# A change to a kernel

A Trainium2 kernel in raw Bass. Each change is traced through the code before it is run; then its result is given, and at the end why.

## The kernel

This version passes the check below. Parts that the changes do not touch are left out, as marked.

~~~python
from contextlib import ExitStack
import numpy as np
import concourse.bass as bass
from concourse import mybir
F32 = mybir.dt.float32
F32R = mybir.dt.float32r
BF16 = mybir.dt.bfloat16
I32 = mybir.dt.int32
U32 = mybir.dt.uint32
ALU = mybir.AluOpType
ACT = mybir.ActivationFunctionType
AX = mybir.AxisListType
P = 128
T = 4096
BATCH = 4
SEQ = T // BATCH
CH = 512
NCH = T // CH
EPS = 1e-5
LN_EXP = "natural_log_exp_and_others"
# ... lines 21 to 41 left out
        for lo in range(0, rows.shape[0], step):
# ... lines 43 to 45 left out
def mamba_front(nc, io, keep):
    XN, U, DT, G, XT = keep["XN"], keep["U"], keep["DT"], keep["G"], keep["XT"]
    with ExitStack() as ctx:
        sb = lambda n, s, d=F32: ctx.enter_context(nc.sbuf_tensor("a_" + n, s, d))
        sem = lambda n: ctx.enter_context(nc.semaphore(n))
        bank = lambda n: ctx.enter_context(nc.psum_tensor(n, [P, CH], F32))
# ... lines 52 to 56 left out
        L = sb("L", [P, 2, 2, CH])
# ... lines 58 to 69 left out
        eps, one, ident, selw = keep["eps"], keep["one"], keep["ident"], keep["selw"]
# ... lines 71 to 74 left out
        s_w = sem("a_weights")
# ... lines 76 to 98 left out
        s_l = sem("a_ln_dt")
# ... lines 100 to 111 left out
        def _(sp):
            for b in range(BATCH):
                cols = slice(b * SEQ, (b + 1) * SEQ)
# ... lines 115 to 220 left out
        def _(dve):
# ... lines 222 to 228 left out
            def conv(b, h):
# ... lines 230 to 232 left out
                for k in range(TAPS):
                    for c in range(2):
# ... lines 235 to 238 left out
                        else:
                            dve.wait_ge(s_tap, i * (2 * TAPS - 2) + 2 * (k - 1) + c + 1)
                            ins = nc.vector.scalar_tensor_tensor(out=out, in0=src, scalar=conv_w[:, c, k:k + 1],
# ... lines 242 to 321 left out
def mamba_scan(nc, io, keep):
# ... lines 323 to 327 left out
    with ExitStack() as ctx:
        sb = lambda n, s, d=F32: ctx.enter_context(nc.sbuf_tensor("s_" + n, s, d))
        sem = lambda n: ctx.enter_context(nc.semaphore(n))
        bank = lambda n: ctx.enter_context(nc.psum_tensor(n, [P, CH], F32))
        sel = sb("sel", [P, 2 * NST, P], F32R)
        ident, selw = keep["ident"], keep["selw"]
# ... lines 334 to 347 left out
        ps_y = [bank(f"ps_y{c}") for c in range(2)]
        s_w = sem("s_weights")
# ... lines 350 to 365 left out
        s_m, s_mc, s_mi = sem("s_b_spread_early"), sem("s_b_copied"), sem("s_input_by_pool")
# ... lines 367 to 554 left out
def mamba_back(nc, io, keep):
    XN, U, XT, X1 = keep["XN"], keep["U"], keep["XT"], keep["X1"]
    ones, ident, eps = keep["ones"], keep["ident"], keep["eps"]
    with ExitStack() as ctx:
        sb = lambda n, s, d=F32: ctx.enter_context(nc.sbuf_tensor("k_" + n, s, d))
        def sem(n):
            keep["used_too"].append(ctx.enter_context(nc.semaphore("k_" + n)))
            return keep["used_too"][-1]
        banks = lambda n: [ctx.enter_context(nc.psum_tensor(f"k_{n}{k}", [P, CH], F32)) for k in range(2)]
        z_w, out_w, norm_w = keep["back_w"]
        s_w = keep["s_kw"]
# ... lines 566 to 573 left out
        s_z, s_sz, s_g, s_ce, s_o, s_t, s_sq, s_m = (sem(n) for n in (
# ... lines 575 to 589 left out
        def _(act):
# ... lines 591 to 597 left out
            def squares(i, k):
                act.wait_ge(s_t, i + 1)
                if i >= 2:
                    act.wait_ge(s_m, i - 1)
                nc.scalar.activation(SQ[:, k, :], chunk(X1, i), ACT.Square).then_inc(s_sq, 1)
            def inv_rms(i, k):
                act.wait_ge(s_m, i + 1)
# ... lines 605 to 623 left out
        def _(dve):
            nc.vector.tensor_tensor(centre[:], ident[:], ones[:], ALU.subtract).then_inc(s_ce, 1)
# ... lines 626 to 629 left out
            dve.wait_ge(s_w, 48)
# ... lines 631 to 645 left out
        def _(pe):
            pe.wait_ge(s_w, 48)
# ... lines 648 to 661 left out
            def mean_square(i, k):
# ... lines 663 to 665 left out
                nc.tensor.matmul(ps_m[k][:], ones[:], SQ[:, k, :], start=True, stop=True).then_inc(s_m, 1)
# ... lines 667 to 679 left out
        sb = lambda n, s, d=F32: ctx.enter_context(nc.sbuf_tensor("m_" + n, s, d))
# ... lines 681 to 687 left out
NT = T // P
PER = CH // P
E0 = 8
HID = 512
HM = HID // P
BIG = 1e30
GROUPS = ((0, 8), (8, 24), (24, 32))
NGR = len(GROUPS)
GBLK = [2 * (hi - lo) + E0 - 1 for lo, hi in GROUPS]
KMAX = max(hi - lo for lo, hi in GROUPS)
QUADS = [(g, j, min(PER, GBLK[g] - j)) for g in range(NGR) for j in range(0, GBLK[g], PER)]
NQ = len(QUADS)
FIRSTB = [sum(n for _, _, n in QUADS[:q]) for q in range(NQ + 1)]
NBLK = FIRSTB[NQ]
QOF = [q for q in range(NQ) for _ in range(QUADS[q][2])]
GQ = [[q for q in range(NQ) if QUADS[q][0] == g] for g in range(NGR)]
GOF = [next(g for g, (lo, hi) in enumerate(GROUPS) if lo <= t < hi) for t in range(NT)]
# ... lines 705 to 711 stand in the diff
    return ap.unsqueeze(2).broadcast_to([ap.shape[0], ap.shape[1], n])
def row_wide(ap, n):
    return ap.unsqueeze(1).broadcast_to([ap.shape[0], n, ap.shape[1]])
def turns(q, ring):
    return q // ring + 1
def projection_weights(keep):
    flat = keep["over"][:].rearrange("p t e -> p (t e)")
    return [flat[:, j * P:(j + 1) * P] for j in range(3)], flat[:, 3 * P:3 * P + 2], flat[:, 4 * P:5 * P]
def ffn(nc, io, keep):
    X1, X2, X2t, ident = keep["X1"], keep["X2"], keep["X2t"], keep["ident"]
    xs, s_xz = keep["xs"], keep["s_xz"]
    ys = [nc.dram_tensor(f"expert_rows_out{g}", [GBLK[g] * P, P], F32).ap() for g in range(NGR)]
    with ExitStack() as ctx:
        sb = lambda n, s, d=F32: ctx.enter_context(nc.sbuf_tensor("f_" + n, s, d))
        def sem(n):
            keep["used_too"].append(ctx.enter_context(nc.semaphore("f_" + n)))
            return keep["used_too"][-1]
        bank = lambda n: ctx.enter_context(nc.psum_tensor("f_" + n, [P, CH], F32))
        ACC = X2t
        X1t = sb("X1t", [P, NT, P])
        gate_w = sb("gate_w", [P, E0])
        sh_w = sb("sh_w", [P, P])
        sh_b = sb("sh_b", [P, P])
        b2big = sb("b2big", [P, NT // 2, P])
        gamma = sb("gamma", [P, P])
        beta = sb("beta", [P, P])
        L = sb("L", [P, NT, E0])
# ... lines 739 to 745 stand in the diff
        comb = sb("comb", [P, NT, E0])
        combT = sb("combT", [P, 2, P])
# ... lines 748 to 766 stand in the diff
        ended = sb("ended", [1, NBLK, E0])
        eidf = sb("eidf", [1, NBLK])
        eid = sb("eid", [1, NBLK], I32)
# ... lines 770 to 774 left out
        HT = sb("HT", [P, RH, HM, P])
        YB = sb("YB", [P, RY, PER, P])
        YG = sb("YG", [P, RG, 2, P])
        stats = sb("stats", [P, NT, 6])
# ... lines 779 to 784 stand in the diff
        s_w, s_b2, s_z, s_k, s_lg, s_sh, s_tr = (sem(n) for n in (
# ... lines 786 to 793 stand in the diff
        s_ys = [sem(f"rows_stored{r}") for r in range(RY)]
        s_g = keep["s_gathered"]
        s_xt, s_xc, s_h, s_ht, s_y, s_yc = (sem(n) for n in (
            "rows_turned", "rows_copied", "hidden", "hidden_gelu", "expert_out", "out_copied"))
        s_add, s_ln, s_v, s_sq, s_fin, s_x2, s_x2c = (sem(n) for n in (
            "rows_added", "norm", "variance", "root", "x2_token_major", "x2_transposed", "x2_copied"))
# ... lines 800 to 805 stand in the diff
                (gate_w[:], io["gate_w"]), (sh_w[:], io["sh_w"]),
                (sh_b[:], io["sh_b"].rearrange("(a n) -> a n", a=1).broadcast_to([P, P])),
                (gamma[:], io["gamma"].rearrange("(a n) -> a n", a=1).broadcast_to([P, P])),
                (beta[:], io["beta"].rearrange("(a n) -> a n", a=1).broadcast_to([P, P])),
            ):
                sp.dma_start(dst, src).then_inc(s_w, 16)
# ... lines 812 to 814 left out
            for t in range(NT // 2):
                sp.dma_start(b2big[t * E0:(t + 1) * E0, t, :], io["b2"]).then_inc(s_b2, 16)
            def rows_in(q):
                g, j, n = QUADS[q]
                if j == 0:
                    sp.wait_ge(s_sc[g], 16 * 2 * (GROUPS[g][1] - GROUPS[g][0]))
                if q >= RXS:
                    sp.wait_ge(s_xt, q - RXS + 1)
                sp.dma_start(XS[:, q % RXS, 0:n, :], xs[g][j * P:(j + n) * P, :].rearrange("(a p) n -> p a n", p=P)).then_inc(s_xl[q % RXS], 16)
            def weights(k):
# ... lines 825 to 830 stand in the diff
            sp.wait_ge(s_ei, 1)
            for k in range(RW):
# ... lines 833 to 835 left out
            for q in range(NQ):
                for k in range(max(FIRSTB[q], RW), FIRSTB[q + 1]):
# ... lines 838 to 841 left out
            for dst, src in (
                [(w[j], io[n]) for j, n in enumerate(("Wq", "Wk", "Wv"))]
                + [(bias[:, j:j + 1], io[n].rearrange("h (k a) -> (h k) a", a=1)) for j, n in enumerate(("bq", "bk"))]
# ... lines 845 to 848 left out
        def _(pool):
            nc.gpsimd.iota(iota_i[:], pattern=[[0, NT], [1, E0]], base=0, channel_multiplier=0).then_inc(s_k, 1)
            nc.gpsimd.memset(trif[:], 0.0).then_inc(s_k, 1)
# ... lines 852 to 862 stand in the diff
            nc.gpsimd.memset(b2big[:], 0.0).then_inc(s_z, 1)
            pool.wait_ge(s_xz, filled(keep, s_xz))
# ... lines 865 to 871 stand in the diff
                                                in_=X1t[:, t, :], in_offset=None, bounds_check=GBLK[g] * P - 1,
                                                oob_is_err=False).then_inc(s_sc[g], 16)
            def gather(g):
                lo, hi = GROUPS[g]
                for r in range(RY):
                    done = [q for q in range(GQ[g][-1] + 1) if q % RY == r]
                    pool.wait_ge(s_ys[r], 16 * len(done))
                for t in range(lo, hi):
                    if t >= RG:
                        pool.wait_ge(s_add, 2 * PER * ((t - RG) // PER + 1))
                    for r in range(2):
                        pool.indirect_dma_start(out=YG[:, t % RG, r, :], out_offset=None, in_=ys[g],
                                                in_offset=bass.IndirectOffsetOnAxis(ap=idx_s[:, r, t:t + 1].bitcast(U32), axis=0),
                                                bounds_check=GBLK[g] * P - 1, oob_is_err=False).then_inc(s_g[t % RG], 16)
# ... lines 886 to 888 left out
            scatter(2)
            gather(1)
# ... lines 891 to 907 stand in the diff
                if k >= RH:
                    act.wait_ge(s_y, k - RH + 1)
                for m in range(HM):
                    nc.scalar.activation(HT[:, k % RH, m, :], ps_h[k % RH][:, m * P:(m + 1) * P], ACT.Gelu,
                                         bias=b1[:, k % RW, m:m + 1]).then_inc(s_ht, 1)
            def rows_out(q):
                g, j, n = QUADS[q]
# ... lines 915 to 917 left out
            def root(g, nth):
                act.wait_ge(s_v, 2 * g + nth)
                part = rstd[:, GROUPS[g][0]:GROUPS[g][1]]
                nc.scalar.activation(part, part, ACT.Sqrt).then_inc(s_sq, 1)
# ... lines 922 to 932 left out
            for i in range(NCH):
                act.wait_ge(s_x2, i + 1)
                nc.scalar.activation(chunk(X2, i), ps_t[i % 2][:], ACT.Copy).then_inc(s_x2c, 1)
        @block.vector
        def _(dve):
            n = 0
            def link(ins):
                nonlocal n
                n += 1
                ins.then_inc(s_rt, 1)
                dve.wait_ge(s_rt, n)
            def also(ins):
# ... lines 945 to 1019 stand in the diff
                if q >= 2:
                    dve.wait_ge(s_h, FIRSTB[q - 1])
                cols = QUADS[q][2] * P
                nc.vector.tensor_copy(XT[:, q % 2, 0:cols], ps_t[q % 2][:, 0:cols]).then_inc(s_xc, 1)
            def out_copy(q):
                dve.wait_ge(s_y, FIRSTB[q + 1])
                if q >= RY:
                    dve.wait_ge(s_ys[q % RY], 16 * turns(q - RY, RY))
                cols = QUADS[q][2] * P
                nc.vector.tensor_copy(YB[:, q % RY].rearrange("p a n -> p (a n)")[:, 0:cols], ps_y[q % 2][:, 0:cols]).then_inc(s_yc, 1)
# ... lines 1030 to 1039 left out
            def variance(g, done):
                part = slice(*GROUPS[g])
                dve.wait_ge(s_ln, done)
                nc.vector.tensor_scalar(rstd[:, part], mv[:, part, 1], EPS, None, ALU.add).then_inc(s_v, 1)
            def inverse(g, nth):
                part = slice(*GROUPS[g])
                dve.wait_ge(s_sq, 2 * g + nth)
                dve.wait_ge(s_ln, mark(nc.vector.reciprocal(rstd[:, part], rstd[:, part])))
            def combine(i):
                tiles = range(i * PER, (i + 1) * PER)
                g = GOF[i * PER]
                part = slice(i * PER, (i + 1) * PER)
                dve.wait_ge(s_sc[g], 16 * 2 * (GROUPS[g][1] - GROUPS[g][0]))
                mark(nc.vector.tensor_tensor(X1t[:, part, :], X1t[:, part, :], row_wide(beta[:], PER), ALU.add))
                if i == 0:
                    dve.wait_ge(s_a0, NCH)
# ... lines 1056 to 1068 left out
            def residual(g):
                tiles = range(*GROUPS[g])
# ... lines 1071 to 1082 left out
                variance(g, aggregate(tiles, at))
            def normalise(g):
                inverse(g, 2)
                for t in range(*GROUPS[g]):
                    nc.vector.tensor_scalar(ACC[:, t, :], ACC[:, t, :], mv[:, t, 0:1], rstd[:, t:t + 1],
                                            ALU.subtract, ALU.mult).then_inc(s_fin, 1)
            rows_copy(0)
# ... lines 1090 to 1095 stand in the diff
                    variance(0, combine(1))
                elif q == BESIDE + 2:
                    residual(0)
                elif q == BESIDE + 3:
                    normalise(0)
                elif q == NQ - 1:
# ... lines 1102 to 1109 left out
            residual(2)
            normalise(2)
        @block.tensor
# ... lines 1113 to 1148 stand in the diff
                    pe.wait_ge(s_xc, q - 1)
                for a in range(QUADS[q][2]):
                    mm = nc.tensor.transpose(ps_t[q % 2][:, a * P:(a + 1) * P], XS[:, q % RXS, a, :], ident[:])
                mm.then_inc(s_xt, 1)
            def up(k):
                q = QOF[k]
                a = k - FIRSTB[q]
                pe.wait_ge(s_xc, q + 1)
                pe.wait_ge(s_ew[k % RW], 32 * turns(k, RW))
                if k >= RH:
                    pe.wait_ge(s_ht, HM * (k - RH + 1))
                for m in range(HM):
                    mm = nc.tensor.matmul(ps_h[k % RH][:, m * P:(m + 1) * P], w1[:, k % RW, m * P:(m + 1) * P], XT[:, q % 2, a * P:(a + 1) * P],
                                          start=True, stop=True)
                mm.then_inc(s_h, 1)
            def down(k):
                q = QOF[k]
                a = k - FIRSTB[q]
# ... lines 1167 to 1173 stand in the diff
                for m in range(HM):
                    mm = nc.tensor.matmul(ps_y[q % 2][:, a * P:(a + 1) * P], HT[:, k % RH, m, :], w2_e[:, m * P:(m + 1) * P],
                                          start=m == 0, stop=m == HM - 1)
                mm.then_inc(s_y, 1)
            pe.wait_ge(s_ix, 1)
            turn(0)
            expert = {}
            pe.wait_ge(s_ei, 1)
# ... lines 1182 to 1187 stand in the diff
            up_and_turn(0)
            up_and_turn(1)
            for k in range(NBLK):
# ... lines 1191 to 1196 stand in the diff
                if i >= 2:
                    pe.wait_ge(s_x2c, i - 1)
                for t in range(PER):
                    mm = nc.tensor.transpose(ps_t[i % 2][:, t * P:(t + 1) * P], ACC[:, i * PER + t, :], ident[:])
# ... lines 1201 to 1221 left out
RP = 4
# ... lines 1223 to 1225 left out
TOPK = 4
CAP = P
SLOTS = E1 * CAP
# ... lines 1229 to 1239 left out
def attn_project(nc, io, keep, dram):
    X2, Vt, Q, K = keep["X2"], keep["Vt"], keep["Q"], keep["K"]
    with ExitStack() as ctx:
        sb = lambda n, s, d=F32: ctx.enter_context(nc.sbuf_tensor("p_" + n, s, d))
        sem = lambda n: ctx.enter_context(nc.semaphore("p_" + n))
        bank = lambda n: ctx.enter_context(nc.psum_tensor("p_" + n, [P, CH], F32))
# ... lines 1246 to 1252 left out
        s_w = keep["s_pw"]
# ... lines 1254 to 1259 left out
        def _(sp):
# ... lines 1261 to 1268 left out
            for k in range(RQ):
                sp.wait_ge(s_d[k], 16 * 2 * PARTS * NCH // RQ)
# ... lines 1271 to 1284 left out
        def _(act):
            act.wait_ge(s_w, 16 * 6)
# ... lines 1287 to 1306 left out
        def _(dve):
            dve.wait_ge(s_w, 16 * 6)
            def third(i, k):
                for x in range(2):
                    dve.wait_ge(s_p1, i * 2 + x + 1)
                    nc.vector.tensor_tensor(parts[:, i % RQ, x, 2, :], rest[:, k, x, :], parts[:, i % RQ, x, 1, :], ALU.subtract).then_inc(s_p2, 1)
# ... lines 1313 to 1339 left out
GE = 4
NGE = E1 // GE
QTR = NT // BATCH
BEYOND = 1 << 17
IDS, PRB, DST = P, P + TOPK, P + 2 * TOPK
ROW = P + 3 * TOPK
# ... lines 1346 to 1393 left out
def attend_and_route(nc, io, keep, dram, slots):
    Vt, CX, ident, Q, K, s_ld = keep["Vt"], keep["CX"], keep["ident"], keep["Q"], keep["K"], keep["s_ld"]
    X, XM, ex, oh, w2 = keep["X2t"], keep["XM"], keep["over"], keep["oh"], keep["w2"]
    with ExitStack() as ctx:
        sb = lambda n, s, d=F32: ctx.enter_context(nc.sbuf_tensor("t_" + n, s, d))
        sem = lambda n: ctx.enter_context(nc.semaphore("t_" + n))
        bank = lambda n, m=1: ctx.enter_context(nc.psum_tensor("t_" + n, [P, m * CH], F32))
        VG = sb("VG", [P, 2, QT, GH * VW])
        PT = sb("PT", [P, RP, GH, CH])
# ... lines 1403 to 1420 left out
        top = sb("top", [P, QTR, 8])
        idx = sb("idx", [P, QTR, 8], U32)
# ... lines 1423 to 1425 left out
        iota = sb("iota", [P, QTR, E1])
# ... lines 1427 to 1431 left out
        M = sb("M", [P, QTR, E1], BF16)
        tri = sb("tri", [P, P], BF16)
        ones = sb("ones", [P, P], BF16)
        base = sb("base", [P, QTR + 1, E1])
        pos = sb("pos", [P, QTR, E1])
        posj = sb("posj", [P, TOPK, QTR])
        slot = sb("slot", [P, TOPK, QTR])
        past_cap = sb("past_cap", [P, TOPK, QTR])
        idx_s = sb("idx_s", [P, TOPK, NT], I32)
# ... lines 1441 to 1443 left out
        s_m, s_mb = sem("mask_f32"), sem("mask")
# ... lines 1445 to 1447 left out
        s_st, s_exp, s_mk, s_pv, s_vg = (sem(n) for n in ("scores2", "exped", "masked", "context", "v_group"))
        s_ev = sem("context_copied")
        s_dr, s_mq = sem("reciprocal"), sem("max_chain")
        s_zb = keep["s_zb"]
        s_w, s_zw, s_c0, s_bo = (sem(n) for n in ("route_weights", "w2_zeroed", "consts", "bias_added"))
        s_r, s_ln, s_v, s_sq, s_n = (sem(n) for n in ("residual", "norm", "variance", "sqrt", "normed"))
        s_rt, s_if, s_nt, s_e, s_pr, s_rm, s_x, s_sc = (sem(n) for n in (
# ... lines 1455 to 1492 left out
        def _(pool):
# ... lines 1494 to 1541 left out
            for gi in range(TG):
                for n, (c, kt, r) in enumerate(BLOCKS):
# ... lines 1544 to 1550 left out
                    if kt >= c * PER:
                        pool.wait_ge(s_exp, pair_use(gi, n) + 2 + AHEAD)
                        part = PT[:, n % RP, :, 0:P]
# ... lines 1554 to 1572 left out
        def _(act):
# ... lines 1574 to 1581 left out
            def turned(q, k):
                for p in range(2):
                    act.wait_ge(s_st, turn_use(q, k) + p + 1)
                    if k:
                        act.wait_ge(s_p1, route_use(q, "out", p) + 1)
                    elif q:
                        act.wait_ge(s_p1, route_use(q - 1, "logits") + 1)
                    nc.scalar.activation(CXT[:, p, :], ps_s[p][:, 0:CH], ACT.Copy).then_inc(s_exp, 1)
# ... lines 1590 to 1594 left out
            def route_exp(q, lo, hi):
                act.wait_ge(s_e, 2 * unit(q, lo) + 2)
                tiles = slice(q * QTR + lo, q * QTR + hi)
# ... lines 1598 to 1625 left out
        def _(dve):
# ... lines 1627 to 1654 left out
            def divide(gi, c, use):
# ... lines 1656 to 1664 left out
                for t in range(PER):
                    ins = nc.vector.tensor_tensor(out[:, t], src[:, t, :, 0:DK], den[:, c, t].unsqueeze(2).broadcast_to([P, GH, DK]), ALU.mult)
                ins.then_inc(s_mx, 1)
            m = l = 0
            def link(ins):
                nonlocal m
                m += 1
                ins.then_inc(s_rt, 1)
                dve.wait_ge(s_rt, m)
            def also(ins):
                nonlocal m
                m += 1
                ins.then_inc(s_rt, 1)
# ... lines 1678 to 1709 left out
            def choose(q, lo, hi):
                tiles = slice(q * QTR + lo, q * QTR + hi)
                dve.wait_ge(s_mx, route_use(q, "logits", lo // PER) + 1 + BANKS1)
                for t in range(lo, hi):
                    also(nc.vector.max(top[:, t, :], LG[:, t, :]))
                yield
                dve.wait_ge(s_rt, m)
                for t in range(lo, hi):
                    also(nc.vector.max_index(idx[:, t, :], top[:, t, :], LG[:, t, :]))
                    if t == PER - 1:
                        yield
                yield
                dve.wait_ge(s_rt, m)
                nc.vector.tensor_copy(idxf[:, lo:hi], idx[:, lo:hi]).then_inc(s_if, 1)
                nc.vector.tensor_tensor(ex[:, tiles, :], LG[:, lo:hi], wide(top[:, lo:hi, 0], E1), ALU.subtract).then_inc(s_e, 1)
                nc.vector.tensor_tensor(ex4[:, lo:hi], top[:, lo:hi, 0:TOPK], wide(top[:, lo:hi, 0], TOPK), ALU.subtract).then_inc(s_e, 1)
                dve.wait_ge(s_if, unit(q, lo) + 1)
                nc.vector.tensor_copy(XM[:, tiles, IDS:IDS + TOPK], idxf[:, lo:hi, 0:TOPK]).then_inc(s_nt, 1)
                yield
                dve.wait_ge(s_pl, TOPK * q)
                for j in range(TOPK):
                    nc.vector.tensor_tensor(oh[:, j, lo:hi], iota[:, lo:hi], wide(idxf[:, lo:hi, j], E1), ALU.is_equal).then_inc(s_oh, 1)
                    if j % 2:
                        yield
                if q + 1 < BATCH:
                    return
                dve.wait_ge(s_oh, TOPK * (unit(q, lo) + 1))
                if lo == 0:
                    dve.wait_ge(s_ov, q)
                for j in range(2):
                    also(nc.vector.tensor_tensor(pair[:, j, lo:hi], oh[:, 2 * j, lo:hi], oh[:, 2 * j + 1, lo:hi], ALU.add))
                yield
                dve.wait_ge(s_rt, m)
                nc.vector.tensor_tensor(M[:, lo:hi], pair[:, 0, lo:hi], pair[:, 1, lo:hi], ALU.add).then_inc(s_rm, 1)
            def counts(q, use, lo, hi):
# ... lines 1745 to 1747 left out
                for t in range(lo, hi):
                    ins = nc.vector.tensor_tensor(base[:, t + 1, :], base[:, t, :], ps_1[use % BANKS1][:, (t - lo) * E1:(t - lo + 1) * E1], ALU.add)
# ... lines 1750 to 1757 left out
            def place(q, lo, hi):
                tiles = slice(q * QTR + lo, q * QTR + hi)
                dve.wait_ge(s_mx, route_use(q, "rank", 2 * (lo // PER) + 1) + 1 + BANKS1)
                if q + 1 < BATCH:
                    for _ in range(7):
                        yield
                    dve.wait_ge(s_pl, TOPK * (q + 1))
                else:
                    for j in range(TOPK):
                        also(nc.vector.tensor_tensor(oh[:, j, lo:hi], oh[:, j, lo:hi], pos[:, lo:hi], ALU.mult))
                    dve.wait_ge(s_rt, m)
                link(nc.vector.tensor_reduce(posj[:, :, lo:hi], oh[:, :, lo:hi], AX.X, ALU.add))
                yield
                experts = idxf[:, lo:hi, 0:TOPK].rearrange("p t j -> p j t")
                sl, pc = slot[:, :, lo:hi], past_cap[:, :, lo:hi]
                link(nc.vector.tensor_scalar(sl, posj[:, :, lo:hi], float(CAP - 1), None, ALU.min))
                link(nc.vector.scalar_tensor_tensor(out=sl, in0=experts, scalar=float(CAP), in1=sl, op0=ALU.mult, op1=ALU.add))
                link(nc.vector.tensor_scalar(pc, posj[:, :, lo:hi], float(CAP), float(BEYOND), ALU.is_ge, ALU.mult))
                link(nc.vector.tensor_tensor(pc, pc, sl, ALU.add))
                nc.vector.tensor_copy(idx_s[:, :, tiles], pc).then_inc(s_x, 1)
                yield
                dve.wait_ge(s_pr, 2 * unit(q, lo) + 2)
                link(nc.vector.tensor_reduce(total[:, lo:hi], ex[:, tiles, :], AX.X, ALU.add))
                link(nc.vector.reciprocal(total[:, lo:hi], total[:, lo:hi]))
                nc.vector.tensor_tensor(XM[:, tiles, PRB:PRB + TOPK], ex4[:, lo:hi], wide(total[:, lo:hi], TOPK), ALU.mult).then_inc(s_nt, 1)
                yield
                link(nc.vector.tensor_tensor(ex[:, tiles, :], ex[:, tiles, :], wide(total[:, lo:hi], E1), ALU.mult))
                link(nc.vector.scalar_tensor_tensor(out=beyond[:, lo:hi], in0=pos[:, lo:hi], scalar=float(CAP), in1=M[:, lo:hi], op0=ALU.is_ge, op1=ALU.mult))
                yield
                nc.vector.tensor_tensor(ex[:, tiles, :], ex[:, tiles, :], beyond[:, lo:hi], ALU.mult).then_inc(s_ov, 1)
# ... lines 1788 to 1929 left out
            def logits(q, use, lo, hi):
                pe.wait_ge(s_exp, turn_use(q, 1) + (hi - 1) // PER + 1 + AHEAD)
                pe.wait_ge(s_mx, use + 1)
                for t in range(lo, hi):
                    mm = nc.tensor.matmul(ps_1[use % BANKS1][:, (t - lo) * E1:(t - lo + 1) * E1], CXT[:, t // PER, t % PER * P:(t % PER + 1) * P], router[:],
                                          start=True, stop=True)
                mm.then_inc(s_p1, 1)
# ... lines 1937 to 1989 left out
def attention(nc, io, keep, slots):
# ... lines 1991 to 1995 left out
    QK = keep["QK"]
    with ExitStack() as ctx:
        sb = lambda n, s, d=F32: ctx.enter_context(nc.sbuf_tensor("c_" + n, s, d))
        own = dict(keep, Vt=sb("Vt", [P, NT, P]), Q=[QK[:, 2 * g] for g in range(NG)], K=[QK[:, 2 * g + 1] for g in range(NG)],
                   s_ld=[ctx.enter_context(nc.semaphore(f"heads_loaded{g}")) for g in range(NG)])
        attn_project(nc, io, own, dram)
        attend_and_route(nc, io, own, dram, slots)
def moe_experts(nc, io, keep, slots, out4, last_rows):
    ident, w1, w2, over, overT = keep["ident"], keep["w1"], keep["w2"], keep["over"], keep["overT"]
    RX = 4
    with ExitStack() as ctx:
        sb = lambda n, s, d=F32: ctx.enter_context(nc.sbuf_tensor("e_" + n, s, d))
        sem = lambda n: ctx.enter_context(nc.semaphore("e_" + n))
        bank = lambda n: ctx.enter_context(nc.psum_tensor("e_" + n, [P, CH], F32))
        x = sb("x", [P, RX, GE, ROW])
        xT = sb("xT", [P, 2, CH])
        S = sb("S", [P, 2, GE, I1])
# ... lines 2013 to 2019 left out
        mine = sb("mine", [P, RX, GE, 2, TOPK])
# ... lines 2021 to 2023 left out
        ps_h = [bank(f"ps_h{k}") for k in range(2)]
        ps_t = [bank(f"ps_t{k}") for k in range(2)]
        ps_y = [bank(f"ps_y{k}") for k in range(2)]
# ... lines 2027 to 2031 left out
        s_id, s_q, s_nt, s_l, s_ot, s_oc = (sem(n) for n in (
            "ids", "note_chain", "noted", "last_row", "over_turned", "over_copied"))
# ... lines 2034 to 2193 left out
    X, XM, ident, overT = keep["X2t"], keep["XM"], keep["ident"], keep["overT"]
    NP = NT // PER
    with ExitStack() as ctx:
        sb = lambda n, s, d=F32: ctx.enter_context(nc.sbuf_tensor("y_" + n, s, d))
        sem = lambda n: ctx.enter_context(nc.semaphore("y_" + n))
# ... lines 2199 to 2267 left out
def attend_and_moe(nc, io, keep, out):
    slots = keep["slots"]
    last_rows = nc.dram_tensor("last_slot_outputs", [E1, P], F32).ap()
    with ExitStack() as ctx:
        QK = ctx.enter_context(nc.sbuf_tensor("heads", [P, 2 * NG, GH, SEQ], BF16))
        flat = lambda lo, hi: QK[:, lo:hi].rearrange("p a j t -> p (a j t)").bitcast(F32)
# ... lines 2274 to 2284 left out
        sb = lambda n, s, d=F32: ctx.enter_context(nc.sbuf_tensor(n, s, d))
# ... lines 2286 to 2294 left out
        keep["slots"] = nc.dram_tensor("slots", [SLOTS, ROW], F32).ap()
# ... lines 2296 to 2314 left out
        gate_w=gated("gate_W"), sh_w=gated("shared_W"), sh_b=gated("shared_b"), gamma=gated("gamma"), beta=gated("beta"),
# ... lines 2316 to 2330 left out
~~~

## The check

Each version is built for the chip and then run in the instruction-level simulator with its race detector on. The run must end, and the outputs must be finite and agree with the reference within bounds. A version can fail by a data race, a semaphore race, a deadlock, NaN or inf, wrong values, a read of memory that it has not written, or a refusal by the build. The simulator fills memory that was never written with NaN and refuses most reads of bytes that still belong to an earlier tile.

## Change 1, to the kernel above

~~~diff
--- before.py
+++ after.py
@@ -705,7 +705,8 @@
 RW = 6
 RXS = 3
 RY = 3
-RH = 4
+RH = 3
+PARTS_OF = ((0, 1), (1, NGR))
 RG = 16
 BESIDE = GQ[1][4]
 def wide(ap, n):
@@ -739,7 +740,6 @@
         iota_i = sb("iota_i", [P, NT, E0], I32)
         iota = sb("iota", [P, NT, E0])
         oh = sb("oh", [P, 2, NT, E0])
-        eq = sb("eq", [P, NT, E0])
         top = sb("top", [P, 2, NT])
         idx = sb("idx", [P, 2, NT])
         wt = sb("wt", [P, 3, NT])
@@ -748,19 +748,22 @@
         trif = sb("trif", [P, P])
         tri = sb("tri", [P, P], BF16)
         onesb = sb("onesb", [P, P], BF16)
-        M = sb("M", [P, E0 * NT], BF16)
-        reset = sb("reset", [P, E0, NT])
+        sizes = [GROUPS[hi - 1][1] - GROUPS[lo][0] for lo, hi in PARTS_OF]
+        by_part = lambda n, shape, d=F32: [sb(f"{n}{p}", shape(nt), d) for p, nt in enumerate(sizes)]
+        eq = by_part("eq", lambda nt: [P, nt, E0])
+        M = by_part("M", lambda nt: [P, E0 * nt], BF16)
+        reset = by_part("reset", lambda nt: [P, E0, nt])
         reset_e = sb("reset_e", [P, NGR, E0])
-        seen = sb("seen", [P, E0, NT])
-        pos = sb("pos", [P, E0, NT])
+        seen = by_part("seen", lambda nt: [P, E0, nt])
+        pos = by_part("pos", lambda nt: [P, E0, nt])
         steps_i = sb("steps_i", [P, KMAX], I32)
         steps = sb("steps", [P, KMAX])
         more = sb("more", [P, NGR, E0, KMAX])
         nblk = sb("nblk", [P, NGR * E0])
         ends = sb("ends", [P, NGR * E0])
         begins = sb("begins", [P, NGR * E0])
-        prod = sb("prod", [P, 2, NT, E0])
-        slot = sb("slot", [P, 2, NT])
+        prod = by_part("prod", lambda nt: [P, 2, nt, E0])
+        slot = by_part("slot", lambda nt: [P, 2, nt])
         idx_s = sb("idx_s", [P, 2, NT], I32)
         blk_i = sb("blk_i", [1, max(GBLK)], I32)
         blk = sb("blk", [1, max(GBLK)])
@@ -779,6 +782,7 @@
         mv = sb("mv", [P, NT, 2])
         rstd = sb("rstd", [P, NT])
         ps_h = [bank(f"ps_h{m}") for m in range(RH)]
+        ps_r = bank("ps_r")
         ps_y = [bank(f"ps_y{k}") for k in range(2)]
         ps_t = [bank(f"ps_t{k}") for k in range(2)]
         s_w2 = sem("w2_loaded")
@@ -786,8 +790,8 @@
             "weights", "b2_loaded", "b2_zeroed", "constants", "logits", "shared", "x_turned"))
         s_l, s_gelu, s_x1t, s_rt, s_d, s_exp, s_m, s_rk = (sem(n) for n in (
             "logits_copied", "shared_gelu", "x_token_major", "route", "difference", "gate_exp", "mask", "ranks"))
-        s_ix, s_ei, s_cb, s_ct, s_ctc, s_b2m, s_shb, s_a0 = (sem(n) for n in (
-            "slots", "block_experts", "comb", "comb_t", "comb_t_copied", "b2_sum", "shared_bias", "acc_begun"))
+        s_ix, s_ei, s_cb, s_ct, s_ctc, s_b2m, s_a0 = (sem(n) for n in (
+            "slots", "block_experts", "comb", "comb_t", "comb_t_copied", "b2_sum", "acc_begun"))
         s_sc = keep["s_dispatched"]
         s_xl = [sem(f"rows_loaded{r}") for r in range(RXS)]
         s_ew = [sem(f"expert_weights{r}") for r in range(RW)]
@@ -800,6 +804,7 @@
         ctx.enter_context(nc.allow_non_contiguous_dma(reason="small per-feature vectors"))
         block = ctx.enter_context(nc.Block())
         view = lambda a: a[:].rearrange("p e t -> p t e")
+        part_of = lambda k: 0 if QUADS[QOF[k]][0] < PARTS_OF[0][1] else 1
         @block.sync
         def _(sp):
             for dst, src in (
@@ -825,6 +830,8 @@
                 if k >= RW:
                     sp.wait_ge(s_y, k - RW + 1)
                 r = k % RW
+                if k == FIRSTB[GQ[1][0]]:
+                    sp.wait_ge(s_ei, 2)
                 one_e = bass.ds(sp.value_load(eid[0:1, k:k + 1], min_val=0, max_val=E0 - 1), 1)
                 sp.dma_start(w1[:, r, :], io["W1"][one_e].rearrange("a p n -> p (a n)")).then_inc(s_ew[r], 16)
                 sp.dma_start(b1[:, r, :], io["b1T"][one_e].rearrange("a p m -> p (a m)")).then_inc(s_ew[r], 16)
@@ -852,11 +859,14 @@
             pool.wait_ge(s_k, 2)
             nc.gpsimd.affine_select(out=trif[:], in_=trif[:], compare_op=ALU.is_gt, fill=-1.0, base=0,
                                     pattern=[[1, P]], channel_multiplier=-1).then_inc(s_k, 1)
-            nc.gpsimd.memset(reset[:], 1.0).then_inc(s_k, 1)
+            for p in range(2):
+                nc.gpsimd.memset(reset[p][:], 1.0).then_inc(s_k, 1)
             nc.gpsimd.memset(reset_e[:], 1.0).then_inc(s_k, 1)
-            pool.wait_ge(s_k, 5)
-            for lo, hi in GROUPS:
-                nc.gpsimd.memset(reset[:, :, lo:lo + 1], 0.0).then_inc(s_k, 1)
+            pool.wait_ge(s_k, 6)
+            for p, (a, z) in enumerate(PARTS_OF):
+                for lo, hi in GROUPS[a:z]:
+                    lo -= GROUPS[a][0]
+                    nc.gpsimd.memset(reset[p][:, :, lo:lo + 1], 0.0).then_inc(s_k, 1)
             nc.gpsimd.memset(reset_e[:, :, 0:1], 0.0).then_inc(s_k, 1)
             nc.gpsimd.iota(steps_i[:], pattern=[[P, KMAX]], base=0, channel_multiplier=0).then_inc(s_k, 1)
             nc.gpsimd.iota(blk_i[:], pattern=[[1, max(GBLK)]], base=0, channel_multiplier=0).then_inc(s_k, 1)
@@ -865,7 +875,7 @@
             def scatter(g):
                 lo, hi = GROUPS[g]
                 pool.wait_ge(s_x1t, -(-hi // PER))
-                pool.wait_ge(s_ix, 1)
+                pool.wait_ge(s_ix, 1 if g < PARTS_OF[0][1] else 2)
                 for t in range(lo, hi):
                     for r in range(2):
                         pool.indirect_dma_start(out=xs[g], out_offset=bass.IndirectOffsetOnAxis(ap=idx_s[:, r, t:t + 1].bitcast(U32), axis=0),
@@ -891,17 +901,21 @@
             gather(2)
         @block.scalar
         def _(act):
-            nc.scalar.preload_act_table_set(LN_EXP)
-            for i in range(NCH):
+            nc.scalar.preload_act_table(ACT.Gelu)
+            def row_major(i):
                 act.wait_ge(s_tr, i + 1)
                 nc.scalar.activation(X1t[:, i * PER:(i + 1) * PER, :].rearrange("p t n -> p (t n)"), ps_t[i % 2][:], ACT.Copy).then_inc(s_x1t, 1)
+            for i in range(4):
+                row_major(i)
+            for i in range(NCH):
+                act.wait_ge(s_sh, i + 1)
+                nc.scalar.activation(ACC[:, i * PER:(i + 1) * PER, :].rearrange("p t n -> p (t n)"), ps_y[i % 2][:], ACT.Gelu).then_inc(s_gelu, 1)
+                if i + 4 < NCH:
+                    row_major(i + 4)
+            nc.scalar.preload_act_table_set(LN_EXP)
             act.wait_ge(s_d, 1)
             nc.scalar.activation(wt[:, 2, :], wt[:, 0, :], ACT.Exp).then_inc(s_exp, 1)
             nc.scalar.preload_act_table(ACT.Gelu)
-            for i in range(NCH):
-                act.wait_ge(s_shb, i + 1)
-                part = ACC[:, i * PER:(i + 1) * PER, :].rearrange("p t n -> p (t n)")
-                nc.scalar.activation(part, part, ACT.Gelu).then_inc(s_gelu, 1)
             def hidden(k):
                 act.wait_ge(s_h, k + 1)
                 act.wait_ge(s_ew[k % RW], 32 * turns(k, RW))
@@ -945,75 +959,88 @@
                 nonlocal n
                 n += 1
                 ins.then_inc(s_rt, 1)
-            dve.wait_ge(s_k, 8 + NGR)
+            dve.wait_ge(s_k, 9 + NGR)
             also(nc.vector.tensor_copy(iota[:], iota_i[:]))
             also(nc.vector.tensor_copy(tri[:], trif[:]))
             also(nc.vector.memset(onesb[:], 1.0))
             also(nc.vector.tensor_copy(steps[:], steps_i[:]))
             also(nc.vector.tensor_copy(blk[:], blk_i[:]))
-            dve.wait_ge(s_lg, 1)
-            nc.vector.tensor_copy(L[:].rearrange("p t e -> p (t e)"), ps_h[0][:, 0:NT * E0]).then_inc(s_l, 1)
-            dve.wait_ge(s_l, 1)
-            dve.wait_ge(s_rt, n)
-            for r in range(2):
-                link(nc.vector.tensor_reduce(top[:, r, :], L[:], AX.X, ALU.max))
-                link(nc.vector.tensor_tensor(eq[:], L[:], wide(top[:, r, :], E0), ALU.is_equal))
-                link(nc.vector.scalar_tensor_tensor(out=eq[:], in0=eq[:], scalar=-float(E0), in1=iota[:], op0=ALU.mult, op1=ALU.add))
-                link(nc.vector.tensor_reduce(idx[:, r, :], eq[:], AX.X, ALU.min))
-                link(nc.vector.tensor_scalar(idx[:, r, :], idx[:, r, :], float(E0), None, ALU.add))
-                link(nc.vector.tensor_tensor(oh[:, r], iota[:], wide(idx[:, r, :], E0), ALU.is_equal))
-                if r == 0:
-                    link(nc.vector.scalar_tensor_tensor(out=L[:], in0=oh[:, 0], scalar=-BIG, in1=L[:], op0=ALU.mult, op1=ALU.add))
-            nc.vector.tensor_tensor(M[:].rearrange("p (e t) -> p t e", t=NT), oh[:, 0], oh[:, 1], ALU.add).then_inc(s_m, 1)
+            flat = lambda a: a[:].rearrange("p e t -> p (e t)")
+            def choose(p):
+                lo, hi = GROUPS[PARTS_OF[p][0]][0], GROUPS[PARTS_OF[p][1] - 1][1]
+                tiles = slice(lo, hi)
+                dve.wait_ge(s_lg, p + 1)
+                nc.vector.tensor_copy(L[:, tiles, :].rearrange("p t e -> p (t e)"), ps_r[:, lo * E0:hi * E0]).then_inc(s_l, 1)
+                dve.wait_ge(s_l, p + 1)
+                dve.wait_ge(s_rt, n)
+                for r in range(2):
+                    link(nc.vector.tensor_reduce(top[:, r, tiles], L[:, tiles, :], AX.X, ALU.max))
+                    link(nc.vector.tensor_tensor(eq[p][:], L[:, tiles, :], wide(top[:, r, tiles], E0), ALU.is_equal))
+                    link(nc.vector.scalar_tensor_tensor(out=eq[p][:], in0=eq[p][:], scalar=-float(E0), in1=iota[:, tiles, :], op0=ALU.mult, op1=ALU.add))
+                    link(nc.vector.tensor_reduce(idx[:, r, tiles], eq[p][:], AX.X, ALU.min))
+                    link(nc.vector.tensor_scalar(idx[:, r, tiles], idx[:, r, tiles], float(E0), None, ALU.add))
+                    link(nc.vector.tensor_tensor(oh[:, r, tiles, :], iota[:, tiles, :], wide(idx[:, r, tiles], E0), ALU.is_equal))
+                    if r == 0:
+                        link(nc.vector.scalar_tensor_tensor(out=L[:, tiles, :], in0=oh[:, 0, tiles, :], scalar=-BIG, in1=L[:, tiles, :],
+                                                            op0=ALU.mult, op1=ALU.add))
+                nc.vector.tensor_tensor(M[p][:].rearrange("p (e t) -> p t e", t=hi - lo), oh[:, 0, tiles, :], oh[:, 1, tiles, :], ALU.add).then_inc(s_m, 1)
+            def place(p):
+                a, z = PARTS_OF[p]
+                first_tile, nt = GROUPS[a][0], sizes[p]
+                cols = E0 * nt
+                counts, below = ps_r[:, CH - 2 * cols:CH - cols], ps_r[:, CH - cols:CH]
+                mine = slice(a * E0, z * E0)
+                dve.wait_ge(s_rk, 2 * p + 2)
+                link(nc.vector.tensor_tensor_scan(flat(seen[p]), flat(reset[p]), counts, 0.0, ALU.mult, ALU.add))
+                also(nc.vector.tensor_tensor(flat(pos[p]), flat(seen[p]), below, ALU.add))
+                for g in range(a, z):
+                    also(nc.vector.tensor_tensor(more[:, g], wide(seen[p][:, :, GROUPS[g][1] - first_tile - 1], KMAX), row_wide(steps[:], E0), ALU.is_gt))
+                dve.wait_ge(s_rt, n)
+                link(nc.vector.tensor_reduce(nblk[:, mine], more[:, a:z].rearrange("p g e k -> p (g e) k"), AX.X, ALU.add))
+                link(nc.vector.tensor_tensor_scan(ends[:, mine], reset_e[:, a:z].rearrange("p g e -> p (g e)"), nblk[:, mine], 0.0, ALU.mult, ALU.add))
+                link(nc.vector.tensor_tensor(begins[:, mine], ends[:, mine], nblk[:, mine], ALU.subtract))
+                for g in range(a, z):
+                    lo, hi = (t - first_tile for t in GROUPS[g])
+                    also(nc.vector.scalar_tensor_tensor(out=pos[p][:, :, lo:hi], in0=wide(begins[:, g * E0:(g + 1) * E0], hi - lo), scalar=float(P),
+                                                        in1=pos[p][:, :, lo:hi], op0=ALU.mult, op1=ALU.add))
+                dve.wait_ge(s_rt, n)
+                tiles = slice(first_tile, first_tile + nt)
+                for r in range(2):
+                    also(nc.vector.tensor_tensor(prod[p][:, r], oh[:, r, tiles, :], view(pos[p]), ALU.mult))
+                dve.wait_ge(s_rt, n)
+                link(nc.vector.tensor_reduce(slot[p][:].rearrange("p r t -> p (r t)"), prod[p][:].rearrange("p r t e -> p (r t) e"), AX.X, ALU.add))
+                nc.vector.tensor_copy(idx_s[:, :, tiles], slot[p][:]).then_inc(s_ix, 1)
+                first = begin = sum(GBLK[:a])
+                for g in range(a, z):
+                    also(nc.vector.tensor_tensor(ended[:, first:first + GBLK[g], :], row_wide(ends[0:1, g * E0:(g + 1) * E0], GBLK[g]),
+                                                 wide(blk[:, 0:GBLK[g]], E0), ALU.is_le))
+                    first += GBLK[g]
+                dve.wait_ge(s_rt, n)
+                link(nc.vector.tensor_reduce(eidf[:, begin:first], ended[:, begin:first, :], AX.X, ALU.add))
+                nc.vector.tensor_scalar(eid[:, begin:first], eidf[:, begin:first], float(E0 - 1), None, ALU.min).then_inc(s_ei, 1)
+            choose(0)
+            place(0)
+            choose(1)
             nc.vector.tensor_tensor(wt[:, 0, :], top[:, 1, :], top[:, 0, :], ALU.subtract).then_inc(s_d, 1)
-            dve.wait_ge(s_rk, 2)
-            flat = lambda a: a[:].rearrange("p e t -> p (e t)")
-            link(nc.vector.tensor_tensor_scan(flat(seen), flat(reset), ps_h[2][:, 0:E0 * NT], 0.0, ALU.mult, ALU.add))
-            also(nc.vector.tensor_tensor(flat(pos), flat(seen), ps_h[1][:, 0:E0 * NT], ALU.add))
-            for g, (lo, hi) in enumerate(GROUPS):
-                also(nc.vector.tensor_tensor(more[:, g], wide(seen[:, :, hi - 1], KMAX), row_wide(steps[:], E0), ALU.is_gt))
-            dve.wait_ge(s_rt, n)
-            link(nc.vector.tensor_reduce(nblk[:], more[:].rearrange("p g e k -> p (g e) k"), AX.X, ALU.add))
-            link(nc.vector.tensor_tensor_scan(ends[:], reset_e[:].rearrange("p g e -> p (g e)"), nblk[:], 0.0, ALU.mult, ALU.add))
-            link(nc.vector.tensor_tensor(begins[:], ends[:], nblk[:], ALU.subtract))
-            for g, (lo, hi) in enumerate(GROUPS):
-                also(nc.vector.scalar_tensor_tensor(out=pos[:, :, lo:hi], in0=wide(begins[:, g * E0:(g + 1) * E0], hi - lo), scalar=float(P),
-                                                    in1=pos[:, :, lo:hi], op0=ALU.mult, op1=ALU.add))
-            dve.wait_ge(s_rt, n)
-            for r in range(2):
-                also(nc.vector.tensor_tensor(prod[:, r], oh[:, r], view(pos), ALU.mult))
-            dve.wait_ge(s_rt, n)
-            link(nc.vector.tensor_reduce(slot[:].rearrange("p r t -> p (r t)"), prod[:].rearrange("p r t e -> p (r t) e"), AX.X, ALU.add))
-            nc.vector.tensor_copy(idx_s[:], slot[:]).then_inc(s_ix, 1)
-            first = 0
-            for g in range(NGR):
-                also(nc.vector.tensor_tensor(ended[:, first:first + GBLK[g], :], row_wide(ends[0:1, g * E0:(g + 1) * E0], GBLK[g]),
-                                             wide(blk[:, 0:GBLK[g]], E0), ALU.is_le))
-                first += GBLK[g]
-            dve.wait_ge(s_rt, n)
-            link(nc.vector.tensor_reduce(eidf[:], ended[:], AX.X, ALU.add))
-            nc.vector.tensor_scalar(eid[:], eidf[:], float(E0 - 1), None, ALU.min).then_inc(s_ei, 1)
-            dve.wait_ge(s_exp, 1)
-            link(nc.vector.tensor_scalar(wt[:, 0, :], wt[:, 2, :], 1.0, None, ALU.add))
-            link(nc.vector.reciprocal(wt[:, 1, :], wt[:, 0, :]))
-            link(nc.vector.tensor_tensor(wt[:, 2, :], wt[:, 2, :], wt[:, 1, :], ALU.mult))
-            for r in range(2):
-                also(nc.vector.tensor_tensor(oh[:, r], oh[:, r], wide(wt[:, 1 + r, :], E0), ALU.mult))
-            dve.wait_ge(s_rt, n)
-            nc.vector.tensor_tensor(comb[:], oh[:, 0], oh[:, 1], ALU.add).then_inc(s_cb, 1)
-            dve.wait_ge(s_w, 16 * 5)
-            for i in range(NCH):
-                dve.wait_ge(s_sh, i + 1)
-                nc.vector.tensor_tensor(ACC[:, i * PER:(i + 1) * PER, :], ps_y[i % 2][:].rearrange("p (t n) -> p t n", n=P),
-                                        row_wide(sh_b[:], PER), ALU.add).then_inc(s_shb, 1)
-            for h in range(2):
-                dve.wait_ge(s_ct, h + 1)
-                nc.vector.tensor_copy(combT[:, h, :], ps_t[h][:, 0:P]).then_inc(s_ctc, 1)
-            for i in range(NCH):
+            place(1)
+            def shares():
+                dve.wait_ge(s_exp, 1)
+                link(nc.vector.tensor_scalar(wt[:, 0, :], wt[:, 2, :], 1.0, None, ALU.add))
+                link(nc.vector.reciprocal(wt[:, 1, :], wt[:, 0, :]))
+                link(nc.vector.tensor_tensor(wt[:, 2, :], wt[:, 2, :], wt[:, 1, :], ALU.mult))
+                for r in range(2):
+                    also(nc.vector.tensor_tensor(oh[:, r], oh[:, r], wide(wt[:, 1 + r, :], E0), ALU.mult))
+                dve.wait_ge(s_rt, n)
+                nc.vector.tensor_tensor(comb[:], oh[:, 0], oh[:, 1], ALU.add).then_inc(s_cb, 1)
+            def turned_shares():
+                for h in range(2):
+                    dve.wait_ge(s_ct, 2)
+                    nc.vector.tensor_copy(combT[:, h, :], ps_r[:, h * P:(h + 1) * P]).then_inc(s_ctc, 1)
+            def biases(i):
                 dve.wait_ge(s_b2m, i + 1)
                 dve.wait_ge(s_gelu, i + 1)
                 part = ACC[:, i * PER:(i + 1) * PER, :].rearrange("p t n -> p (t n)")
-                nc.vector.scalar_tensor_tensor(out=part, in0=part, scalar=0.5, in1=ps_y[i % 2][:], op0=ALU.mult, op1=ALU.add).then_inc(s_a0, 1)
+                nc.vector.scalar_tensor_tensor(out=part, in0=part, scalar=0.5, in1=ps_r[:], op0=ALU.mult, op1=ALU.add).then_inc(s_a0, 1)
             m = 0
             def rows_copy(q):
                 dve.wait_ge(s_xt, q + 1)
@@ -1090,6 +1117,13 @@
             for q in range(NQ):
                 if q + 1 < NQ:
                     rows_copy(q + 1)
+                if q == 0:
+                    shares()
+                elif q == 1:
+                    turned_shares()
+                elif q < 2 + NCH // 2:
+                    biases(2 * q - 4)
+                    biases(2 * q - 3)
                 if q == BESIDE:
                     combine(0)
                 elif q == BESIDE + 1:
@@ -1113,36 +1147,53 @@
         def _(pe):
             pe.wait_ge(s_w, 16 * 5)
             tile = lambda t: X1[:, t * P:(t + 1) * P]
-            for t in range(NT):
-                mm = nc.tensor.matmul(ps_h[0][:, t * E0:(t + 1) * E0], tile(t), gate_w[:], start=True, stop=True)
-            mm.then_inc(s_lg, 1)
-            for i in range(NCH):
+            def logits(lo, hi):
+                for t in range(lo, hi):
+                    mm = nc.tensor.matmul(ps_r[:, t * E0:(t + 1) * E0], tile(t), gate_w[:], start=True, stop=True)
+                mm.then_inc(s_lg, 1)
+            def turned(i):
                 if i >= 2:
                     pe.wait_ge(s_x1t, i - 1)
                 for t in range(PER):
                     mm = nc.tensor.transpose(ps_t[i % 2][:, t * P:(t + 1) * P], tile(i * PER + t), ident[:])
                 mm.then_inc(s_tr, 1)
-            pe.wait_ge(s_m, 1)
-            nc.tensor.matmul(ps_h[2][:, 0:E0 * NT], onesb[:], M[:], start=True, stop=True).then_inc(s_rk, 1)
-            nc.tensor.matmul(ps_h[1][:, 0:E0 * NT], tri[:], M[:], start=True, stop=True).then_inc(s_rk, 1)
+            def shared(i):
+                if i >= 2:
+                    pe.wait_ge(s_gelu, i - 1)
+                for t in range(PER):
+                    out = ps_y[i % 2][:, t * P:(t + 1) * P]
+                    nc.tensor.matmul(out, tile(i * PER + t), sh_w[:], start=True, stop=False)
+                    mm = nc.tensor.matmul(out, ident[:], sh_b[:], start=False, stop=True)
+                mm.then_inc(s_sh, 1)
+            def ranks(p):
+                cols = E0 * sizes[p]
+                pe.wait_ge(s_m, p + 1)
+                nc.tensor.matmul(ps_r[:, CH - 2 * cols:CH - cols], onesb[:], M[p][:], start=True, stop=True).then_inc(s_rk, 1)
+                nc.tensor.matmul(ps_r[:, CH - cols:CH], tri[:], M[p][:], start=True, stop=True).then_inc(s_rk, 1)
+            logits(0, sizes[0])
+            for i in range(2):
+                turned(i)
+            pe.wait_ge(s_l, 1)
+            logits(sizes[0], NT)
+            ranks(0)
+            for i in range(2, 4):
+                turned(i)
             for i in range(NCH):
-                if i >= 2:
-                    pe.wait_ge(s_shb, i - 1)
-                for t in range(PER):
-                    mm = nc.tensor.matmul(ps_y[i % 2][:, t * P:(t + 1) * P], tile(i * PER + t), sh_w[:], start=True, stop=True)
-                mm.then_inc(s_sh, 1)
-            pe.wait_ge(s_cb, 1)
-            pe.wait_ge(s_x1t, NCH)
-            for h in range(2):
-                nc.tensor.transpose(ps_t[h][:, 0:P], comb[:, h * 16:(h + 1) * 16, :].rearrange("p t e -> p (t e)"), ident[:]).then_inc(s_ct, 1)
-            pe.wait_ge(s_b2, 16 * NT // 2)
-            pe.wait_ge(s_ctc, 2)
-            for i in range(NCH):
-                pe.wait_ge(s_shb, min(i + 7, NCH))
-                if i >= 2:
-                    pe.wait_ge(s_a0, i - 1)
+                shared(i)
+                if i + 4 < NCH:
+                    turned(i + 4)
+            ranks(1)
+            def comb_turned():
+                pe.wait_ge(s_cb, 1)
+                for h in range(2):
+                    nc.tensor.transpose(ps_r[:, h * P:(h + 1) * P], comb[:, h * 16:(h + 1) * 16, :].rearrange("p t e -> p (t e)"), ident[:]).then_inc(s_ct, 1)
+            def b2_sum(i):
+                pe.wait_ge(s_b2, 16 * NT // 2)
+                pe.wait_ge(s_ctc, 2)
+                if i:
+                    pe.wait_ge(s_a0, i)
                 cols = b2big[:, (i % 4) * PER:(i % 4 + 1) * PER, :].rearrange("p t n -> p (t n)")
-                nc.tensor.matmul(ps_y[i % 2][:], combT[:, i // 4, :], cols, start=True, stop=True).then_inc(s_b2m, 1)
+                nc.tensor.matmul(ps_r[:], combT[:, i // 4, :], cols, start=True, stop=True).then_inc(s_b2m, 1)
             def turn(q):
                 pe.wait_ge(s_xl[q % RXS], 16 * turns(q, RXS))
                 if q >= 2:
@@ -1167,7 +1218,7 @@
                 pe.wait_ge(s_ht, HM * (k + 1))
                 if a == 0:
                     if q < 2:
-                        pe.wait_ge(s_a0, NCH)
+                        pe.wait_ge(s_gelu, NCH)
                     else:
                         pe.wait_ge(s_yc, q - 1)
                 w2_e = w2[:, bass.ds(expert[k], 1), :].rearrange("p a n -> p (a n)")
@@ -1182,6 +1233,8 @@
             pe.wait_ge(s_w2, 16 * E0)
             def up_and_turn(k):
                 up(k)
+                if k == FIRSTB[GQ[1][0]]:
+                    pe.wait_ge(s_ei, 2)
                 expert[k] = pe.value_load(eid[0:1, k:k + 1], min_val=0, max_val=E0 - 1)
                 if k == FIRSTB[QOF[k]] and QOF[k] + 1 < NQ:
                     turn(QOF[k] + 1)
@@ -1191,6 +1244,11 @@
                 if k + 2 < NBLK:
                     up_and_turn(k + 2)
                 down(k)
+                q, nth = QOF[k], k - FIRSTB[QOF[k]]
+                if q == 1 and nth == 0:
+                    comb_turned()
+                elif 2 <= q < 2 + NCH // 2 and nth < 2:
+                    b2_sum(2 * q - 4 + nth)
             pe.wait_ge(s_xc, NQ)
             for i in range(NCH):
                 pe.wait_ge(s_fin, (i + 1) * PER)
~~~

### Trace

1. The hunks in order.
- RH goes 4 to 3; PARTS_OF = ((0,1),(1,3)) is new.
- eq, M, reset, seen, pos, prod and slot become per-part lists with sizes = [8, 24].
- PSUM: ps_h has 3 banks, ps_r is new, ps_y 2 and ps_t 2.
- s_shb is removed. Weight loads wait s_ei 2 at k == FIRSTB[GQ[1][0]].
- Pool: two reset memsets, the s_k counts, and scatter waiting s_ix 1 or 2.
- Act: row_major and the shared Gelu interleave, reading ps_y directly.
- DVE: choose/place per part; shares, turned_shares and biases move into the q loop.
- PE: logits in two calls, shared with a bias matmul, ranks, comb_turned, b2_sum; down waits s_gelu.

2. Constants. GBLK = 2*8+7 = 23, 2*16+7 = 39, 2*8+7 = 23. With PER = 4, QUADS per group are 6, 10, 6, so NQ = 22 and NBLK = 85. FIRSTB[6] = 23. GQ[1][0] = 6, and BESIDE = GQ[1][4] = 10. part_of is defined but no printed line calls it.

3. PSUM count: 3+1+2+2 = 8 banks of 2 KiB, exactly 8. SBUF: eq 8*8+24*8 floats equals the old 32*8, and the other split buffers match likewise. HT loses one slot of 4*128*4 = 2048 bytes per partition. Space shrinks.

4. Pool s_k. Increments: iota, memset trif, affine_select = 3; reset memsets 2 = 5; reset_e = 6. The wait of 6 matches. Then 3 column memsets (part 0: lo 0; part 1: lo 0 and 16), reset_e column, two iotas: 12. DVE waits 9+NGR = 12. The group-2 start 24-8 = 16 is right inside 24. The old total was 5+3+3 = 11 = 8+3, consistent.

5. First logits. PE writes ps_r columns 0:64 for tiles 0..7, s_lg 1. DVE choose(0) copies 0:64, s_l 1. PE waits s_l 1, then writes 64:256 and s_lg 2, then ranks(0) after s_m 1: cols = 64, counts in 384:448, below in 448:512. Could DVE be reading ps_r while PE writes 64:256? The copy is done at s_l 1, and choose works in SBUF afterwards. place(0) waits s_rk 2, after the logits and both rank matmuls. choose(1) waits s_lg 2 and copies 64:256. PE next touches ps_r in ranks(1), which waits s_m 2, after that copy. cols = 192: counts 128:320, below 320:512. This overwrites logits already copied, and place(0) reads precede M[1] in DVE order with waited links. The scan link is waited; the `pos` add is waited through dve.wait_ge(s_rt, n). Closed.

6. Does the start=True of a rank matmul harm others in ps_r? Only bits are cleared, and no accumulation is open there. Inside shared(i), `start=True, stop=False` on columns t*P, then `start=False` on the same columns before the next t. The Trainium skill's PSUM page says a first_mm clears the bits of the bank's quadrants; the next matmul at the same columns finds its bits set and adds. The t+1 start then clears bits for t, whose group is finished. Closed. ident @ sh_b: out = ident.T @ sh_b, with sh_b broadcast over partitions [P,P], giving sh_b per row. The value tile.T@sh_w + sh_b matches the old sum. PE waits s_w 16*5, which covers sh_b. ident serves the transposes as before.

7. Act and PE interleave. Act: row_major 0..3 need s_tr 1..4. PE: turned(0), turned(1), wait s_l 1, logits, ranks(0) waiting s_m 1, turned(2) waiting s_x1t 1, turned(3) waiting 2. Then shared(0), turned(4) waiting s_x1t 3 (row_major(2) done), shared(1), turned(5) waiting 4, shared(2) waiting s_gelu 1, turned(6) waiting s_x1t 5, which follows gelu(0) in Act. shared(3) waits s_gelu 2, turned(7) waits s_x1t 6 after gelu(1). shared(7) waits s_gelu 6. No cycle: each Act item needs an earlier PE item. Gelu(i) waits s_sh i+1 and reads ps_y[i%2]; shared(i) reuses the bank after s_gelu i-1, which is the read of i-2. Closed.

8. Does DVE depend on Act early? s_d comes from choose(1) with s_lg 2. Act's Exp waits s_d after all Gelu. Exp reads wt[:,0], and shares waits s_exp 1. Rows_copy waits s_xt. `top` is complete at s_d? In choose(1) every reduce is linked. In choose(0) likewise. Closed.

9. Part views. M[p] `p (e t) -> p t e` with t=nt, out [P,nt,8], inputs the same. s_m 1, 2: M's inputs oh were linked. M[p] is written on DVE and read by PE at s_m p+1. `seen[p][:, :, GROUPS[g][1]-first_tile-1]`: part 0 gives index 7; part 1 gives 15 and 23. With reset at 16, seen restarts for group 2.
But `below` is tri @ M only and adds partitions before within one tile; `seen` accumulates counts inclusively per tile, and reset holds per group. pos = seen + below, with tri/onesb signs as before: trif is filled with -1 against onesb's inclusive count, so below cancels the tail. Unchanged formula.

10. ends. The scan over `reset_e[:, a:z]` flattened resets at each group's first expert. reset_e and nblk slices are contiguous. pos add: `lo, hi = (t - first_tile ...)` with begins per g. `also` writes to disjoint lo:hi of pos[p], after the wait on the pos add. prod[p][:, r] is [P,nt,E0]. The slot reduce gives [P, 2*nt]; copy into idx_s[:, :, tiles] has shape [P,2,nt]. In place, does `nc.vector.tensor_copy(idx_s...)` get waited before its input? The link waited. The place(1) `also` in ended: first = sum(GBLK[:1]) = 23; 39 and 23 reach 85. eidf slice linked, eid to s_ei.

11. eid waits. SP: one wait s_ei 1, then k < RW = 6 only uses part 0. weights(23) waits s_ei 2 and later k follow. PE: up_and_turn(23) waits s_ei 2 before value_load. DVE writes eid[23:85] while SP or PE reads eid[0:23]: distinct bytes. PE waits `s_ix, 1` then turn(0); SP's rows_in waits s_sc[g], which for g ≥ 1 needs scatter with s_ix 2. Does `act` read eid? No printed line does so.

12. Scatter on Pool: scatter(0) reads idx_s columns 0:8 while DVE later writes columns 8:32. The pool order left out includes scatter(0), scatter(1). scatter(1) waits s_x1t 6, needing Act gelu(1), which needs PE shared(1), fine. Its semaphores do not depend on DVE's q loop: s_ix 2 is provided by place(1), after ranks(1).

13. Is there a deadlock between PE and DVE? ranks(1) on PE follows shared(7), which waits s_gelu 6. Gelu needs only PE. DVE place(1) waits s_rk 4, while Act continues. Then PE waits s_ix 1, turn(0). s_xl[0] needs scatter(0). turn(q) writes ps_t[q%2]; the old path waited s_x1t NCH and s_ctc 2. Now turn(0) writes ps_t[0] and turn(1) writes ps_t[1] with no wait on s_x1t. Could row_major(6), row_major(7) still read ps_t[0], ps_t[1]? ranks(1) comes after shared(7), which waits s_gelu 6, i.e. gelu(5). Act order: gelu(2), row_major(6), gelu(3), row_major(7), gelu(4). s_gelu 6 is an in-order increment after row_major(7). In semaphore terms, gelu(5) completing implies the earlier Act instruction on the strict FIFO started before it; the PSUM page states ScalarE queues are strict FIFO. Does any wait cover it? The link between row_major(7) and gelu(5) is queue order only.

14. Is queue order accepted in this code? row_major(7) reads ps_t[1]; turn(1) writes it. gelu counts up per completion, and existing waits such as `pe.wait_ge(s_ht, HM*(k-RH+1))` treat one count over several instructions as ordered, so completion in order on one engine is used. Data independently: turn(0) also waits s_xl from scatter(0), which waits s_x1t 2 only. So gelu(5) is the closing event, three Act instructions after row_major(7).

15. ps_h reuse: up(0..2) write ps_h; earlier writers were the logits and the rank matmuls, now in ps_r, so nothing is pending. Gelu reads were the last uses of ps_y, closed. With RH = 3, up(k+2) before down(k): up(3) waits s_ht 4*1, hidden(0). hidden(3) waits s_y 1, down(0), issued before. No cycle.

16. ps_r in the main loop. comb_turned is issued after down(FIRSTB[1] = 4), waiting s_cb 1. DVE shares at q == 0 is after rows_copy(1), which needs s_xt 2; turn(1) is in up_and_turn(0), issued earlier. Shares needs s_exp. Then the loop's out_copy(0) presumably follows in left-out lines, waiting s_y 4. DVE q=1: rows_copy(2) needs s_xt 3 from up_and_turn(4), issued at k=2; turned_shares waits s_ct 2, after down(4). down(4) is in q=1 and waits `s_gelu`, and s_ht. up(4) waits s_xc 2, rows_copy(1), before shares. Closed. comb_turned overwrites ps_r columns 0:256 after place(1)'s reads, ordered through s_cb, whose writer follows waited links.

17. b2_sum(i): q=2 nth 0,1 give i=0,1; the last, q=5, gives i=6,7. FIRSTB[5] = 20, and quad 5 holds 23-20 = 3 blocks, so nth 1 exists. b2_sum(0) waits s_ctc 2: DVE turned_shares at q=1, fine. b2_sum(1) waits s_a0 1, from biases(0) at DVE q=2, after rows_copy(3), needing turn(3) in up_and_turn(FIRSTB[2] = 8), issued at k=6, and out_copy(1), needing s_y 8 at k=7. down(8), b2_sum(0), down(9), then b2_sum(1) waits biases(0). DVE q=2 then biases(1) waits s_b2m 2. b2_sum(1) follows. Then up_and_turn(12) at k=10 waits s_xc 4, rows_copy(3), done; turn(4) waits s_xc 3. At q=3: b2_sum(2) waits s_a0 2, fine. At q=5, rows_copy(6) precedes biases(6) on DVE; it needs turn(6), issued in up_and_turn(20) at k=18. turn(6) needs s_xl, from rows_in(6), which needs s_sc[1], scatter(1); that does not need DVE q=5. SP rows_in(6) waits s_xt 4. SP order puts weights before; weights(19) waits s_y 14. Both sit behind earlier PE work. Closed.

18. combine(0) at q=10 reads s_a0 8; biases ended at q=5. The ACC overwrite order: gelu writes ACC, biases waits s_gelu. ACC = X2t and X1t reads are unchanged. turned_shares reads ps_r columns h*P, waits ct 2 before both copies, so no bank conflict with the second transpose. b2_sum's PE write follows ctc 2. The Act engine never reads ps_r. The b2_sum on ps_r: full width 512 in one bank, legal.

19. Removed DVE waits. The old `dve.wait_ge(s_w, 16*5)` covered gamma/beta/sh_b for DVE's later reads, such as beta in combine: `row_wide(beta[:], PER)`. The s_w loads number 5: gate_w, sh_w, sh_b, gamma, beta. DVE now never waits s_w in a printed line. Is beta's arrival ordered? PE waited s_w 80 before its first logits, and DVE waits s_lg, so the order carries through s_lg transitively. The same holds for gamma. The removed s_shb waits had no other reader. Closed.

20. L for shape: `ps_r[:, lo*E0:hi*E0]` is 8*8=64 and 64:256. The rearrange on L[:, tiles, :] is contiguous. `prod[p][:, r]` and the view of pos[p] agree. The 4-D `prod` rearrange `(r t)` merges a full tensor. `ended` row_wide of a one-partition slice is unchanged. M is BF16 0/1 from fp32; counts are exact.

21. Forecast. The riskiest new access is turn(0)/turn(1) writing ps_t after row_major(6)/(7); it closes by `pe.wait_ge(s_gelu, i - 1)` in shared(7) with Act's strict queue. The b2_sum/biases hand-off over one bank closes by s_a0. No fault was found on the printed lines, so a pass is forecast.

Verdict before the run: it passes the check (chance of passing: 77 in 100).

### Result

The version passed the check.

## Why change 1 passed

A near version failed with a data race:

~~~text
PsumBankConflict: PSUM bank conflict (core 0): DVE READ(f_ps_r) and the earlier PE WRITE(f_ps_r) both use PSUM bank 3, partitions 0-31, and nothing orders them: the earlier instruction is PE instruction #852 and engine DVE is only synchronized with PE instructions through #851.
Prior Instruction I-8485 :  PE Matmult out=[dt.float32@f_ps_r_set+128:[[512, 128], [1, 128]]] in=[dt.float32@ident_set:[[128, 128], [1, 128]], dt.float32@f_comb_set+128:[[256, 128], [1, 128]]] start_tensor_calc=True stop_tensor_calc=True is_transpose=True tile_size=(128, 128) tile_position=(0, 0)  update:S[f_comb_t]++1
[cut]
~~~

From that version to this one:

~~~diff
--- before.py
+++ after.py
@@ -1035,5 +1035,5 @@
             def turned_shares():
                 for h in range(2):
-                    dve.wait_ge(s_ct, h + 1)
+                    dve.wait_ge(s_ct, 2)
                     nc.vector.tensor_copy(combT[:, h, :], ps_r[:, h * P:(h + 1) * P]).then_inc(s_ctc, 1)
             def biases(i):
~~~

The easiest place to break is the turned shares. Before the change, the two transposes went to `ps_t[0]` and `ps_t[1]`, separate banks, so a wait of `h + 1` was enough. Now `comb_turned` writes both into one bank: `ps_r[:, h * P:(h + 1) * P]`, columns 0:128 and 128:256.

`dve.wait_ge(s_ct, 2)` makes both transposes complete before the first copy. The near version waited `h + 1`. At h = 0 it copied columns 0:128 while the second transpose could still write 128:256. Its message names that write: PE instruction #852, output at `f_ps_r` +128, updating `f_comb_t`, while DVE was synchronized only through #851. The columns are disjoint, but the bank is the same.

The deciding rule is in the message and in the Trainium skill's PSUM page: two engines on one bank and quadrant must be ordered, whatever the addresses.

The rest of the bank's hand-offs are also closed. `ranks(1)` waits `s_m` 2, after both logit copies. `comb_turned` waits `s_cb`. `b2_sum` waits `s_ctc` 2, and from i = 1 `s_a0` i, so each bias read ends before the next write. The simulator pass says nothing about timing on the chip (not run).

The trace in hindsight. The forecast was right. Step 18 decided it: "waits ct 2 before both copies, so no bank conflict with the second transpose". Step 21 ranked a different access, the `ps_t` reuse, as riskiest.

Step 14 is false in "three Act instructions after row_major(7)": the order is row_major(7), gelu(4), gelu(5), so two. Step 9 is false in "adds partitions before within one tile": `fill=-1.0` stands where column minus partition is not above 0, so `below` subtracts the own and later partitions.

The pass settles for the checker the doubt of steps 13 and 14, that in-order Act completion covers the `ps_t` reuse. Steps 12 and 16 rested partly on left-out order: the scatter calls and `out_copy`.

To carry over. When a change moves outputs from separate PSUM banks into column ranges of one bank, check that the reader's wait covers every write to that bank by the other engine that does not itself wait for the read, not only the write of the columns it reads.
